# A change to a kernel

A Trainium2 kernel in raw Bass. Each change is traced through the code before it is run; then its result is given, and at the end why.

## The reference

~~~python
import numpy as np
import jax
import jax.numpy as jnp
def _softmax(x, axis=-1):
    return jax.nn.softmax(x, axis=axis)
def _gelu(x):
    return jax.nn.gelu(x, approximate=True)
def _silu(x):
    return jax.nn.silu(x)
def _sigmoid(x):
    return jax.nn.sigmoid(x)
def _layernorm(x, axis=-1, eps=1e-05):
    m = jnp.mean(x, axis=axis, keepdims=True)
    v = jnp.var(x, axis=axis, keepdims=True)
    return (x - m) / jnp.sqrt(v + eps)
def _scatter_add(tgt, idx, src, axis=0):
    return tgt.at[idx].add(src)
def _segment_sum(src, seg, n):
    return jax.ops.segment_sum(src, seg, n)
kernel_name = 'mk_adj_resnorm_d1_adj_r2_c253b2'
def setup_inputs(seed: int=0):
    np.random.seed(seed)
    _w = jnp.asarray
    def _rec_inputs():
        import jax
        import jax.numpy as jnp
        _gk = jax.random.key(seed)
        x = -0.0005207 + 1.001 * jax.random.normal(jax.random.fold_in(_gk, 1), (8192, 128), jnp.float32)
        _w = (1.0 + jnp.arange(8192, dtype=jnp.float32)) ** (-0.5)
        _w = _w / _w.mean()
        _pij = jnp.clip(0.00195312 * _w[:, None] * _w[None, :], 0.0, 1.0)
        _a = jax.random.uniform(jax.random.fold_in(_gk, 2), (8192, 8192)) < _pij
        adj = _a.astype(jnp.int32)
        return (x, adj)
    x, adj = _rec_inputs()
    def _L0_gnn_setup():
        import jax, jax.numpy as jnp
        import numpy as np
        ALPHA = 0.2
        MASK_VAL = -9000000000000000.0
        key = jax.random.key(seed)
        k1, k2, k3, k4 = jax.random.split(key, 4)
        N, Fin, Fout = (4096, 128, 128)
        h = jax.random.normal(k1, (N, Fin), dtype=jnp.float32)
        adj = jax.random.randint(k2, (N, N), 0, 2, dtype=jnp.int32)
        W = jax.random.normal(k3, (Fin, Fout), dtype=jnp.float32) * 0.06
        a = jax.random.normal(k4, (2 * Fout, 1), dtype=jnp.float32) * 0.06
        return {'h': h, 'adj': adj, 'W': W, 'a': a}
    _L0_gnn_all = _L0_gnn_setup()
    _L0_gnn_in = {k: v for k, v in _L0_gnn_all.items() if k in ('W', 'a')}
    del _L0_gnn_all
    return {'x': x, 'adj': adj, 'L0_gnn_W': _L0_gnn_in['W'], 'L0_gnn_a': _L0_gnn_in['a']}
def reference(x, adj, L0_gnn_W, L0_gnn_a):
    import jax
    import jax.numpy as jnp
    def _L0_gnn_ref(h, adj, W, a):
        import jax, jax.numpy as jnp
        import numpy as np
        ALPHA = 0.2
        MASK_VAL = -9000000000000000.0
        Fout = W.shape[1]
        Wh = h @ W
        a1, a2 = (a[:Fout, 0], a[Fout:, 0])
        e = (Wh @ a1)[:, None] + (Wh @ a2)[None, :]
        e = jnp.where(e > 0, e, ALPHA * e)
        e = jnp.where(adj > 0, e, MASK_VAL)
        attention = jax.nn.softmax(e, axis=1)
        h_prime = attention @ Wh
        return jax.nn.elu(h_prime)
    x = _layernorm(x + _L0_gnn_ref(x, adj, L0_gnn_W, L0_gnn_a), axis=-1)
    return x
_drawn_inputs = setup_inputs
def setup_inputs(seed=0):
    import zlib
    import numpy as np
    out = dict(_drawn_inputs(seed))
    spreads = {}
    factors = {}
    for name, (base, spread) in spreads.items():
        noise = np.random.default_rng([zlib.crc32(name.encode()), seed]).standard_normal(out[name].shape)
        drawn = base * np.exp(spread * noise) if base else spread * noise
        out[name] = jnp.asarray(drawn.astype(out[name].dtype))
    for name, factor in factors.items():
        out[name] = (out[name] * factor).astype(out[name].dtype)
    return out
~~~

## The kernel

This version passes the check below. Parts that the changes do not touch are left out, as marked.

~~~python
from contextlib import ExitStack
import concourse.bass as bass
from concourse import mybir
ALU = mybir.AluOpType
ACT = mybir.ActivationFunctionType
F32 = mybir.dt.float32
F16 = mybir.dt.float16
I32 = mybir.dt.int32
U8 = mybir.dt.uint8
F8 = mybir.dt.float8e4
AX = mybir.AxisListType
P = 128
LEAK = 0.2
LN_EPS = 1e-5
TINY = 1e-30
V_TOP = 16384.0
MASKED = -9e15
NARROW = 8.0
def gat_kernel(nc, x, adj, W, a, out):
    N, D = x.shape
    assert D == P and N % 512 == 0
    RB = 4
    GROUP = RB * P
    NG = N // GROUP
    NC = N // P
    UC = 2
    SC = 4
    SLABS = NC // SC
    RING = 4
    MB = 4
    KB = 2
    KL = 6
    TB = 2
    LATE_PAIRS = 10
    PAIR_LEAD = 4
    FIRST_SPLIT = 2
    SPLIT_BLOCKS = RB
    WARM = 10
    EARLY = 1
    DB = 4
    SIDE_BITS = ((0x01010101, 0x02020202), (0x04040404, 0x08080808))
    ODD_SCALE = 0.25
    STEEP = 1e30
    IB = 4
    PB = 4
    AHEAD = 2
    TAIL = PB
    PACK_LEAD = 5
    NORM_LEAD = 7
    FIRST_DMA = 16
    FIRST_LONG = 10
    PACK_RAMP, NORM_RAMP = SLABS + 4, SLABS + 5
    C1 = D + 1
    CW = D + 2
    X_FIRST = 10
    SP_LOADS = 20
    VQ = NC // SC
    SLAB = SC * GROUP
    with ExitStack() as ctx:
        def sb(name, shape, dt):
            return ctx.enter_context(nc.sbuf_tensor(name, shape, dt))
        def ps(name, shape, dt):
            return ctx.enter_context(nc.psum_tensor(name, shape, dt))
        def sem(name):
            return ctx.enter_context(nc.semaphore(name))
        slabs = sb("slabs", [P, RING * SLAB], I32)
        slab = [slabs[:, k * SLAB:(k + 1) * SLAB].rearrange("p (q h m) -> p q h m", q=2, h=2) for k in range(RING)]
        mask_bytes = [sb(f"mask{k}", [P, SLAB], U8) for k in range(MB)]
        mask = [m[:, :].rearrange("p (q m h) -> p q h m", q=2, h=2) for m in mask_bytes]
        mask_ints = [m[:, :].bitcast(I32).rearrange("p (q w) -> p q w", q=2) for m in mask_bytes]
        W8 = SLAB // 8
        packed = [sb(f"packed{k}", [P, W8], I32)[:, :] for k in range(KB)]
        values = sb("values", [P, NC * 4 * C1], F16)
        V = values[:, :].rearrange("p (c k w) -> p c k w", k=4, w=C1)
        s_row = sb("s_row", [P, N], F32)
        neg_t = sb("neg_t", [P, NC], F32)
# ... lines 77 to 86 left out
        assert 2 * PB * W4 <= NC * CW
        assert N <= RING * SLAB and 2 * N <= NC * 2 * C1
        adj_row = slabs[:, 0:N]
        cap = adj_row.bitcast(F32)
# ... lines 91 to 96 left out
        rest_part = rest_words[:, :].rearrange("p (r w) -> p r w", w=C1)
        assert SC == RB and 2 * SC * C1 >= 2 * GROUP
        def prods(m):
            room = (v_words[:, (m + 2) * QW:(m + 3) * QW] if m + 2 < VQ else
                    x_turned[:, :] if m + 2 == VQ else rest_words[:, :]
                    ).rearrange("p (k c w) -> p k c w", c=SC, w=C1)
            return [room[:, k] for k in range(room.shape[1])]
        spare = sb("spare", [P, 1], F32)
        neg_max = sb("neg_max", [P, 1], F32)
# ... lines 106 to 110 left out
        WIDE_Q = range(1, VQ)
        QW = SC * 2 * C1
        s_lines = sb("s_lines", [NC, P], F32)
        s_line = nc.dram_tensor("s_line", (NC, P), F32)
# ... lines 115 to 126 left out
        T_MAX, WH_MAX, T_MIN_NEG, T_NEG, T_NEG_LEAK, WH_INV, TO_TOP, TO_MEAN, RANGE, NARROW_F, TO_TOP_ODD = (
# ... lines 128 to 137 left out
        def pos_words(g, k):
            return (words if g else first_words)[:, k * W4:(k + 1) * W4]
        def neg_words(g, k):
            return pos_words(g, PB + k)
        def sides(words_of):
            return words_of.rearrange("p (c q w) -> p q c w", c=SC, q=2)
        neg_part, mix = (scratch[:, k * RB * C1:(k + 1) * RB * C1].rearrange("p (r w) -> p r w", w=C1)
                         for k in range(2))
# ... lines 146 to 155 left out
        veps = sb("veps", [P, RB], F32)
        rstd = sb("rstd", [P, RB], F32)
        psT = [ps(f"psT{k}", [P, GROUP], F32) for k in range(4)]
        turned = [psT[k][:, 0:GROUP // 2].bitcast(F16).rearrange("p (c m) -> p c m", c=SC) for k in range(TB)]
        turned_words = [psT[k][:, 0:GROUP // 2].bitcast(I32).rearrange("p (c w) -> p c w", c=SC) for k in range(TB)]
        swung = [m.bitcast(F16).rearrange("p (c w) -> p c w", c=SC) for m in swung_words]
        def by_dma(e):
            return e >= FIRST_DMA
        def pe_turns(e):
            return e + 1
        def dma_turns(e):
            k = e - FIRST_DMA
            return k % DB, k // DB + 1
        def turned_mask(n):
            e = n // 2
            if by_dma(e):
                return swung_words[dma_turns(e)[0]].rearrange("p (c w) -> p c w", c=SC)
            return turned_words[(pe_turns(e) - 1) % TB]
        def wait_turned(eng, e):
            if by_dma(e):
                slot, uses = dma_turns(e)
                eng.wait_ge(swung_landed[slot], 16 * uses)
            else:
                eng.wait_ge(psT_ready, pe_turns(e))
        def pack_slot(e):
            return e % KB if e < FIRST_LONG else KB + (e - FIRST_LONG) % KL
        def pack_slot_used_by(e):
            if e < FIRST_LONG:
                return e - KB
            return e - KL if e >= FIRST_LONG + KL else -1
        def turned_last(e):
            return max(d for d in range(e) if not by_dma(d) and pe_turns(d) == pe_turns(e) - TB)
        def pairs_ahead_of(p):
            return [e for e in range(1, NG * SLABS // 2)
                    if not by_dma(e) and (2 * e - 1 if e <= LATE_PAIRS else max(2 * LATE_PAIRS, 2 * e - PAIR_LEAD)) == p]
        def split_block(g, r):
            return g >= FIRST_SPLIT and r < SPLIT_BLOCKS
        def up_to(n, lead, ramp):
            return min(NG * SLABS, n + 1 + min(lead, AHEAD + max(0, n - ramp)))
        acc = [ps(f"acc{r}", [P, 512], F32) for r in range(RB)]
        neg_acc = [psT[r][:, :] for r in range(SPLIT_BLOCKS)]
        p_xt = [psT[2 * k][:, :] for k in range(2)]
        p_srow = psT[1][:, :]
        p_lines = acc[0][0:NC, 0:P]
        p_stat = acc[1][0:3, 0:P]
        p_tops = acc[2][:, 0:3]
        p_mean = psT[3][:, 0:D]
        p_wh = [[acc[2 * k][:, 0:2 * CW], acc[2 * k + 1][:, 0:2 * CW]] for k in range(2)]
        w_in_landed = sem("w_in_landed")
        a_in_landed = sem("a_in_landed")
        x_landed = [sem(f"x_landed{k}") for k in range(NG)]
        slab_landed = [sem(f"slab_landed{k}") for k in range(RING)]
        x_res_landed = sem("x_res_landed")
        swung_landed = [sem(f"swung_landed{k}") for k in range(DB)]
        out_stored = sem("out_stored")
        consts_ready = sem("consts_ready")
        wt_ready = sem("wt_ready")
        wt_copied = sem("wt_copied")
        mean_taken = sem("mean_taken")
        xt_ready = sem("xt_ready")
        xt_copied = sem("xt_copied")
        wh_ready = sem("wh_ready")
        wh_dve = sem("wh_dve")
        wh_act = sem("wh_act")
        lines_turned = sem("lines_turned")
        lines_ready = sem("lines_ready")
        lines_stored = sem("lines_stored")
        srow_landed = sem("srow_landed")
        srow_ready = sem("srow_ready")
        srow_copied = sem("srow_copied")
        gmax_ready = sem("gmax_ready")
        dve_step = sem("dve_step")
        pmax_in = sem("pmax_in")
        tops_turned = sem("tops_turned")
        tops_found = sem("tops_found")
        pmax_out = sem("pmax_out")
# ... lines 232 to 282 left out
        def path_of(eng):
            eng.wait_ge(narrow_ready, 1)
            return eng.value_load(narrow[0:1, 0:1], min_val=0, max_val=1)
        def load_slab(eng, n):
            g, m, k = n // SLABS, n % SLABS, n % RING
            for q in range(2):
                eng.dma_start(slab[k][:, q, :, :], adj_pairs[:, 2 * g + q, :, m * SC * P:(m + 1) * SC * P]
                              ).then_inc(slab_landed[k], 16)
        block = ctx.enter_context(nc.Block())
        @block.sync
        def _(sp):
# ... lines 294 to 304 left out
            with sp.If(path_of(sp) == 1):
# ... lines 306 to 309 left out
                sp.wait_ge(wt_ready, 3)
                for e in range(FIRST_DMA, NG * SLABS // 2):
                    if by_dma(e):
                        slot, uses = dma_turns(e)
# ... lines 314 to 317 left out
            with sp.Else():
                for k in range(RING):
                    sp.wait_ge(slab_landed[k], 32)
                sp.wait_ge(mask_ready, AHEAD)
                sp.dma_start(adj_row, adj_rows[:, 0, :]).then_inc(row_landed, 16)
                with sp.Fori(1, NC) as i:
# ... lines 324 to 333 left out
        def _(pool):
# ... lines 335 to 337 left out
            nc.gpsimd.affine_select(out=ident[:, :], in_=ident[:, :], compare_op=ALU.not_equal, fill=1.0,
                                    base=0, pattern=[[-1, P]], channel_multiplier=1).then_inc(consts_ready, 1)
            pool.wait_ge(consts_ready, 1)
            nc.gpsimd.tensor_copy(ident_h[:, :], ident[:, :]).then_inc(consts_ready, 1)
# ... lines 342 to 344 left out
            def products_of(m):
                cs = slice(m * SC, (m + 1) * SC)
                for prod, q in zip(prods(m), (q1, q2)):
                    nc.gpsimd.tensor_tensor(prod, wh[:, cs, 0:C1],
                                            q[:, cs].unsqueeze(2).broadcast_to([P, SC, C1]), ALU.mult
                                            ).then_inc(prod_ready, 1)
# ... lines 351 to 356 left out
            def rows(m):
                return m.unsqueeze(2).broadcast_to([P, RB, D])
            def number(k, shape):
                ap = numbers[:, k:k + 1]
                return ap.unsqueeze(2).broadcast_to(shape) if len(shape) == 3 else ap.broadcast_to(shape)
            tt = nc.gpsimd.tensor_tensor
            full, few = [P, RB, D], [P, RB]
            STEPS = 7
            def epilogue(g):
                base = 2 + g * STEPS
                n = [0]
                def chain(ins):
                    ins.then_inc(pool_step, 1)
                    n[0] += 1
                    pool.wait_ge(pool_step, base + n[0])
                pool.wait_ge(inverse_ready, 2 * g + 2)
                chain(tt(fill[:, :, :], mean_wh[:, :].unsqueeze(1).broadcast_to(full), rows(empty[:, :]), ALU.mult))
# ... lines 374 to 399 left out
                    tt(rstd[:, one], veps[:, one], numbers[:, 2:3], ALU.pow).then_inc(rstd_ready, 1)
            with pool.Else():
                pool.wait_ge(mv_ready, NG)
                tt(veps[:, :], mv[:, :, 1], number(1, few), ALU.add).then_inc(pool_step, 1)
                pool.wait_ge(pool_step, done + 1)
                tt(rstd[:, :], veps[:, :], number(2, few), ALU.pow).then_inc(rstd_ready, 1)
        @block.scalar
        def _(act):
            act.dma_start(w_in[:, 0:D], W).then_inc(w_in_landed, 16)
            act.dma_start(a_in[:, :], a.rearrange("(k p) o -> p (k o)", p=P),
                          allow_slow_non_contiguous=True).then_inc(a_in_landed, 16)
            def turn_x(g):
                act.wait_ge(xt_ready, g + 1)
                if g >= 2:
                    act.wait_ge(wh_ready, g - 1)
                nc.scalar.copy(x_t[g % 2][:, :], p_xt[g % 2]).then_inc(xt_copied, 1)
            def half_sign(n, q):
                if q == 0:
                    act.wait_ge(slab_landed[n], 32)
                ins = nc.scalar.activation(mask[n][:, q], slab[n][:, q], ACT.Sign)
                if q == 1:
                    ins.then_inc(mask_ready, 1)
            def keep_wh(g):
                act.wait_ge(wh_ready, g + 1)
                half = p_wh[g % 2][1].rearrange("p (c w) -> p c w", w=CW)
                nc.scalar.copy(wh[:, g * RB + 2:(g + 1) * RB, :], half).then_inc(wh_act, 1)
            turn_x(0)
            turn_x(1)
            keep_wh(0)
            for g in range(2, NG):
                turn_x(g)
                if g == 3:
                    act.wait_ge(srow_ready, 1)
                    nc.scalar.copy(s_row[:, 0:GROUP], p_srow).then_inc(srow_copied, 1)
                keep_wh(g - 1)
                if g == 9:
                    half_sign(0, 0)
                if g == 12:
                    half_sign(0, 1)
            keep_wh(NG - 1)
            act.wait_ge(lines_turned, 1)
            nc.scalar.copy(s_lines[:, :], p_lines).then_inc(lines_ready, 1)
            def normalize(n):
                act.wait_ge(slab_landed[n % RING], 32 * (n // RING + 1))
                if n >= MB:
                    act.wait_ge(pack_ready, n - MB + 1)
                nc.scalar.activation(mask[n % MB], slab[n % RING], ACT.Sign).then_inc(mask_ready, 1)
            def load_next(n):
                if SP_LOADS <= n < NG * SLABS - RING:
                    act.wait_ge(mask_ready, n + 1)
                    load_slab(act, n + RING)
            normalize(1)
            act.wait_ge(bias_ready, 2)
            nc.scalar.activation(q1[:, :], neg_t[:, :], ACT.Exp, bias=stat[:, T_NEG], scale=-1.0).then_inc(q_ready, 1)
            nc.scalar.activation(q2[:, :], neg_t[:, :], ACT.Exp, bias=stat[:, T_NEG_LEAK], scale=-LEAK).then_inc(q_ready, 1)
            def factors():
                act.wait_ge(z_ready, 2)
                nc.scalar.activation(alpha[:, :], zmin[:, :], ACT.Exp).then_inc(q_ready, 1)
                nc.scalar.activation(beta[:, :], zmax[:, :], ACT.Exp, scale=-1.0).then_inc(q_ready, 1)
            def high_values(m):
                if m == 0:
                    act.wait_ge(qs_ready, 4)
                if m - 2 in WIDE_Q:
                    act.wait_ge(low_parts, m - 1)
                for k, q in enumerate((q1, q2)):
                    if m in WIDE_Q and k < len(prods(m)):
                        act.wait_ge(prod_ready, 2 * (m - WIDE_Q[0]) + k + 1)
                        ins = nc.scalar.copy(V[:, m * SC:(m + 1) * SC, 2 * k, :], prods(m)[k])
                    else:
                        for c in range(m * SC, (m + 1) * SC):
                            ins = nc.scalar.activation(V[:, c, 2 * k, :], wh[:, c, 0:C1], ACT.Copy, scale=q[:, c:c + 1])
                    ins.then_inc(high_act, 1)
            act.wait_ge(xt_ready, NG)
            high_values(0)
            def compare(g, m, n):
                if n >= IB:
                    act.wait_ge(pos_ready, 2 * (n - IB + 1))
                for c in range(SC // 2, SC):
                    ins = nc.scalar.activation(above[m % IB][:, c * GROUP:(c + 1) * GROUP],
                                               s_row[:, g * GROUP:(g + 1) * GROUP], ACT.Relu,
                                               bias=steep_t[:, m * SC + c:m * SC + c + 1], scale=STEEP)
                ins.then_inc(above_act, 1)
            act.wait_ge(srow_copied, 1)
            act.wait_ge(steep_ready, 1)
            def evacuate(g):
                if type(g) is not int or g > 0:
                    act.wait_ge(total_ready, g)
                for r in range(RB):
                    if r < RB - 1:
                        act.wait_ge(sums_done, (RB - 1) * g + r + 1)
                    else:
                        act.wait_ge(slab_used, SLABS * g + SLABS)
                    i = g * RB + r
                    below = neg_acc[r][:, C1:2 * C1] if split_block(g, r) else acc[r][:, 2 * C1:3 * C1]
                    nc.scalar.activation(neg_part[:, r, :], below, ACT.Copy, scale=beta[:, i:i + 1]).then_inc(part_ready, 1)
                    nc.scalar.activation(rest_part[:, r, :], acc[r][:, C1:2 * C1], ACT.Copy,
                                         scale=alpha[:, i:i + 1]).then_inc(part_ready, 1)
            def elu(g):
                act.wait_ge(h_ready, g + 1)
                nc.scalar.activation(hpos[:, :, :], h[:, :, :], ACT.Relu).then_inc(elu_parts, 1)
                nc.scalar.activation(hneg[:, :, :], h[:, :, :], ACT.Relu, scale=-1.0).then_inc(elu_parts, 1)
                act.wait_ge(elu_parts, 3 * g + 2)
                nc.scalar.activation(hneg[:, :, :], hneg[:, :, :], ACT.Exp, scale=-1.0).then_inc(elu_parts, 1)
            def store(g):
                act.wait_ge(y_ready, g + 1)
                act.dma_start(out_rows[:, bass.ds(g * RB, RB), :], y_out[:, :, :]).then_inc(out_stored, 16)
            def load_res(g):
                if type(g) is not int or g > 0:
                    act.wait_ge(res_ready, g)
                act.dma_start(x_res[:, :, :], x_rows[:, bass.ds(g * RB, RB), :]).then_inc(x_res_landed, 16)
            def group(g, first):
                if g == 1:
                    act.wait_ge(srow_landed, 16)
                for m in range(SLABS):
                    if first and m:
                        high_values(m)
                    if first and m == 3:
                        factors()
                    if m == 9 and not first:
                        elu(g - 1)
                    if m == 1 and g > 1:
                        store(g - 2)
                    if m == 3 and not first:
                        evacuate(g - 1)
                        load_res(g - 1)
                    compare(g, m, g * SLABS + m)
                    n = g * SLABS + m
                    for i in range(up_to(n - 1, NORM_LEAD, NORM_RAMP), up_to(n, NORM_LEAD, NORM_RAMP)):
                        normalize(i)
                        load_next(i - 1)
            def general_rows(i):
                act.wait_ge(scores_ready, i + 1)
                nc.scalar.activation(score, score, ACT.Exp, bias=neg_max[:, 0:1]).then_inc(probs_ready, 1)
            def general_group(g):
                load_res(g)
                for r in range(RB):
                    general_rows(g * RB + r)
                elu(g)
                store(g)
            def lower_sums(r):
                act.wait_ge(sums_done, (RB - 1) * (NG - 1) + r + 1)
                i = (NG - 1) * RB + r
                below = neg_acc[r][:, C1:2 * C1] if split_block(NG - 1, r) else acc[r][:, 2 * C1:3 * C1]
                nc.scalar.activation(neg_part[:, r, :], below, ACT.Copy, scale=beta[:, i:i + 1]).then_inc(part_ready, 1)
                nc.scalar.activation(rest_part[:, r, :], acc[r][:, C1:2 * C1], ACT.Copy,
                                     scale=alpha[:, i:i + 1]).then_inc(part_ready, 1)
            def lower_exp(r):
                act.wait_ge(tail_h, r + 1)
                nc.scalar.activation(hneg[:, r, :], h[:, r, :], ACT.Relu, scale=-1.0).then_inc(tail_exp, 1)
                act.wait_ge(tail_exp, 2 * r + 1)
                nc.scalar.activation(hneg[:, r, :], hneg[:, r, :], ACT.Exp, scale=-1.0).then_inc(tail_exp, 1)
            def last_group(g):
                for r in range(RB):
                    act.wait_ge(last_step, 2 * RB + r + 1)
                    nc.scalar.activation(hneg[:, r, :], hneg[:, r, :], ACT.Exp).then_inc(elu_parts, 1)
                for r in range(0, RB, 2):
                    act.wait_ge(y_ready, g + r + 2)
                    act.dma_start(out_rows[:, g * RB + r:g * RB + r + 2, :], y_out[:, r:r + 2, :]).then_inc(out_stored, 16)
            with act.If(path_of(act) == 1):
                group(0, True)
                for g in range(1, NG):
                    group(g, False)
                store(NG - 2)
                load_res(NG - 1)
                act.wait_ge(total_ready, NG - 1)
# ... lines 565 to 578 left out
        def _(dve):
            chained = [0]
            def link(ins):
                ins.then_inc(dve_step, 1)
                chained[0] += 1
                dve.wait_ge(dve_step, chained[0])
# ... lines 585 to 588 left out
            nc.vector.tensor_copy(w_in[:, D + 1:CW], p_srow[:, 0:1]).then_inc(wt_copied, 1)
            def pack(n):
                e = n // 2
                pair = packed[pack_slot(e)]
                low, high = mask_ints[n % MB][:, 0, :], mask_ints[n % MB][:, 1, :]
                dve.wait_ge(mask_ready, n + 1)
                if n % 2 == 0:
                    if pack_slot_used_by(e) >= 0:
                        wait_turned(dve, pack_slot_used_by(e))
                    nc.vector.scalar_tensor_tensor(pair, high, 1, low, ALU.logical_shift_left,
                                                   ALU.bitwise_or).then_inc(pack_ready, 1)
                else:
                    dve.wait_ge(pack_ready, n)
                    nc.vector.scalar_tensor_tensor(pair, low, 2, pair, ALU.logical_shift_left,
                                                   ALU.bitwise_or).then_inc(join_step, 1)
                    dve.wait_ge(join_step, e + 1)
                    nc.vector.scalar_tensor_tensor(pair, high, 3, pair, ALU.logical_shift_left,
                                                   ALU.bitwise_or).then_inc(pack_ready, 1)
            def compare(g, c0, m):
                for c in range(SC // 2):
                    ins = nc.vector.tensor_scalar(above[m % IB][:, c * GROUP:(c + 1) * GROUP],
                                                  s_row[:, g * GROUP:(g + 1) * GROUP],
                                                  neg_t[:, c0 + c:c0 + c + 1], 255.0, ALU.is_gt, ALU.mult)
                ins.then_inc(above_dve, 1)
            def keep_wh(g):
                dve.wait_ge(wh_ready, g + 1)
                half = p_wh[g % 2][0].rearrange("p (c w) -> p c w", w=CW)
                nc.vector.tensor_copy(wh[:, g * RB:g * RB + 2, :], half).then_inc(wh_dve, 1)
            def largest_wh(g):
                dve.wait_ge(wh_dve, g + 1)
                dve.wait_ge(wh_act, g + 1)
                nc.vector.tensor_reduce(gmax[:, g:g + 1], wh[:, g * RB:(g + 1) * RB, 0:D], AX.XY, ALU.max,
                                        apply_absolute_value=True).then_inc(gmax_ready, 1)
            for g in range(NG):
                keep_wh(g)
                largest_wh(g)
                if g == 3:
                    dve.wait_ge(wh_dve, 1)
                    dve.wait_ge(wh_act, 1)
                    link(nc.vector.tensor_scalar(neg_t[:, 0:EARLY * SC], wh[:, 0:EARLY * SC, D], -1.0, None, ALU.mult))
                if g == 11:
                    dve.wait_ge(srow_copied, 1)
                    compare(0, 0, 0)
                if g == 13:
                    pack(0)
            nc.vector.tensor_reduce(stat[:, 0:1], wh[:, :, D], AX.X, ALU.max).then_inc(pmax_in, 1)
            nc.vector.tensor_reduce(stat[:, 2:3], wh[:, :, D], AX.X, ALU.min, negate=True).then_inc(pmax_in, 1)
            dve.wait_ge(gmax_ready, NG)
            nc.vector.tensor_reduce(stat[:, 1:2], gmax[:, :], AX.X, ALU.max).then_inc(pmax_in, 1)
            nc.vector.tensor_scalar(steep_t[:, :], wh[:, :, D], STEEP, None, ALU.mult).then_inc(steep_ready, 1)
            link(nc.vector.tensor_scalar(neg_t[:, EARLY * SC:], wh[:, EARLY * SC:, D], -1.0, None, ALU.mult))
            dve.wait_ge(tops_turned, 1)
            nc.vector.tensor_reduce(tops[:, :], p_stat, AX.X, ALU.max).then_inc(tops_found, 1)
            dve.wait_ge(pmax_out, 1)
            link(nc.vector.tensor_copy(stat[:, 3:6], p_tops))
            nc.vector.tensor_scalar(stat[:, T_NEG], stat[:, T_MAX], -1.0, None, ALU.mult).then_inc(bias_ready, 1)
            nc.vector.tensor_scalar(stat[:, T_NEG_LEAK], stat[:, T_MAX], -LEAK, None, ALU.mult).then_inc(bias_ready, 1)
            link(nc.vector.tensor_scalar(wh_max[:, :], stat[:, WH_MAX], TINY, None, ALU.max))
            link(nc.vector.reciprocal(stat[:, WH_INV], wh_max[:, :]))
            nc.vector.tensor_scalar(stat[:, TO_TOP_ODD], stat[:, WH_INV], V_TOP * ODD_SCALE, None, ALU.mult)
            link(nc.vector.tensor_scalar(stat[:, TO_TOP], stat[:, WH_INV], V_TOP, None, ALU.mult))
            link(nc.vector.tensor_scalar(wh[:, :, D], wh[:, :, D], 0.0, wh_max[:, 0:1], ALU.mult, ALU.add))
            dve.wait_ge(q_ready, 2)
            for odd, top in ((0, TO_TOP), (1, TO_TOP_ODD)):
                for q in (q1, q2):
                    cols = q[:, :].rearrange("p (d k c) -> p k d c", k=2, c=SC)[:, odd]
                    nc.vector.tensor_scalar(cols, cols, stat[:, top], None, ALU.mult).then_inc(qs_ready, 1)
            dve.wait_ge(qs_ready, 4)
            def low_values(m):
                cs = slice(m * SC, (m + 1) * SC)
                for k, q in enumerate((q1, q2)):
                    dve.wait_ge(high_act, 2 * m + k + 1)
                    if m in WIDE_Q and k < len(prods(m)):
                        ins = nc.vector.tensor_tensor(V[:, cs, 2 * k + 1, :], prods(m)[k], V[:, cs, 2 * k, :], ALU.subtract)
                    else:
                        for c in range(m * SC, (m + 1) * SC):
                            ins = nc.vector.scalar_tensor_tensor(V[:, c, 2 * k + 1, :], wh[:, c, 0:C1], q[:, c:c + 1],
                                                                 V[:, c, 2 * k, :], ALU.mult, ALU.subtract)
                ins.then_inc(low_parts, 1)
            def take_mean():
                dve.wait_ge(wt_ready, 3)
                nc.vector.tensor_scalar(mean_wh[:, :], p_mean, stat[:, TO_MEAN], None, ALU.mult).then_inc(mean_taken, 1)
            def row_factors():
                nc.vector.tensor_scalar(z08[:, :], wh[:, :, D + 1], stat[:, T_MAX], 1.0 - LEAK, ALU.add,
                                        ALU.mult).then_inc(z_step, 1)
                dve.wait_ge(z_step, 1)
                nc.vector.tensor_scalar(zmin[:, :], z08[:, :], 0.0, None, ALU.min).then_inc(z_ready, 1)
                nc.vector.tensor_scalar(zmax[:, :], z08[:, :], 0.0, None, ALU.max).then_inc(z_ready, 1)
            link(nc.vector.tensor_tensor(stat[:, RANGE], stat[:, T_MAX], stat[:, T_MIN_NEG], ALU.add))
            nc.vector.tensor_scalar(stat[:, TO_MEAN], stat[:, WH_INV], 1.0 / N, None, ALU.mult).then_inc(dve_step, 1)
# ... lines 679 to 683 left out
            def split(g, n):
                dve.wait_ge(above_dve, n + 1)
                dve.wait_ge(above_act, n + 1)
                wait_turned(dve, n // 2)
                if n >= PB:
                    dve.wait_ge(slab_used, n - PB + 1)
                for q in range(2):
                    nc.vector.scalar_tensor_tensor(sides(pos_words(g, n % PB))[:, q], turned_mask(n), SIDE_BITS[n % 2][q],
                                                   sides(above_words[n % IB])[:, q], ALU.bitwise_and,
                                                   ALU.bitwise_and).then_inc(pos_ready, 1)
            def rest(g, n):
                for q in range(2):
                    dve.wait_ge(pos_ready, 2 * n + q + 1)
                    ins = nc.vector.scalar_tensor_tensor(sides(neg_words(g, n % PB))[:, q], turned_mask(n),
                                                         SIDE_BITS[n % 2][q], sides(pos_words(g, n % PB))[:, q],
                                                         ALU.bitwise_and, ALU.bitwise_xor)
                ins.then_inc(neg_ready, 1)
# ... lines 701 to 704 left out
                    upper = nc.vector.scalar_tensor_tensor(mix[:, r, :], acc[r][:, 0:C1], alpha[:, i:i + 1],
                                                           neg_part[:, r, :], ALU.mult, ALU.add)
                    if split_block(g, r):
                        upper.then_inc(mix_half, 1)
                        dve.wait_ge(mix_half, (g - FIRST_SPLIT) * SPLIT_BLOCKS + r + 1)
                        nc.vector.scalar_tensor_tensor(mix[:, r, :], neg_acc[r][:, 0:C1], beta[:, i:i + 1],
                                                       mix[:, r, :], ALU.mult, ALU.add).then_inc(mix_ready, 1)
                    else:
                        upper.then_inc(mix_ready, 1)
            def total(g):
                dve.wait_ge(mix_ready, RB * g + RB)
                nc.vector.tensor_tensor(mix[:, :, :], mix[:, :, :], rest_part[:, :, :], ALU.add).then_inc(total_ready, 1)
                dve.wait_ge(total_ready, g + 1)
            def invert(g):
                dve.wait_ge(mix_ready, RB * g + RB)
                nc.vector.tensor_scalar(empty[:, :], mix[:, :, D], 0.0, None, ALU.is_equal).then_inc(inverse_ready, 1)
                nc.vector.scalar_tensor_tensor(den[:, :], mix[:, :, D], 0.0, mix[:, :, D], ALU.is_equal,
                                               ALU.add).then_inc(den_ready, 1)
                dve.wait_ge(den_ready, g + 1)
                nc.vector.reciprocal(rden[:, :], den[:, :]).then_inc(inverse_ready, 1)
            def statistics(g):
                dve.wait_ge(res_ready, g + 1)
                for r in range(RB):
                    nc.vector.bn_stats(bn[:, r, :], h[:, r, :]).then_inc(bn_done, 1)
            def aggregate():
                for r in range(RB):
                    ins = nc.vector.bn_aggr(mv[:, r, :], bn[:, r, :])
                ins.then_inc(mv_ready, 1)
            def group(g, first, last=False):
                for m in range(SLABS):
                    n = g * SLABS + m
                    if m == 2 and not first:
                        combine(g - 1)
                    if m == 11 and not first:
                        dve.wait_ge(bn_done, RB * g)
                    if not first:
                        split(g, n)
                    if m + 1 < SLABS:
                        compare(g, (m + 1) * SC, m + 1)
                    elif not last:
                        if first:
                            dve.wait_ge(srow_landed, 16)
                        compare(g + 1, 0, 0)
                    for i in range(up_to(n - 1, PACK_LEAD, PACK_RAMP), up_to(n, PACK_LEAD, PACK_RAMP)):
                        pack(i)
                    if first:
                        if m:
                            low_values(m)
                        split(g, n)
                    rest(g, n)
                    if first and m == 0:
                        row_factors()
                    if first and m == SLABS - 1:
                        take_mean()
                    if not first:
                        if m == 2:
                            total(g - 1)
                        if m == 3:
                            invert(g - 1)
                        if m == 10:
                            statistics(g - 1)
                        if m == 11:
                            aggregate()
            def general_turns(i, first, out_of):
                with dve.Fori(0, NC // RB) as q:
                    dve.wait_ge(turn_ready, i * (NC // RB) + q + 1)
                    out_of(q).then_inc(turn_copied, 1)
            def general_rows(i):
                step = 3 * i
                dve.wait_ge(row_landed, 16 * (i + 1))
                nc.vector.tensor_scalar(cap, adj_row, 0.0, -0.5, ALU.is_gt, ALU.add)
                nc.vector.tensor_scalar(leaky[:, :], t_row, wh[:, bass.ds(i, 1), D + 1], None,
                                        ALU.add).then_inc(score_step, 1)
                dve.wait_ge(score_step, step + 1)
                nc.vector.scalar_tensor_tensor(leaky[:, :], leaky[:, :], LEAK, leaky[:, :], ALU.mult,
                                               ALU.max).then_inc(score_step, 1)
                dve.wait_ge(score_step, step + 2)
                nc.vector.scalar_tensor_tensor(score, cap, -2.0 * MASKED, leaky[:, :], ALU.mult,
                                               ALU.min).then_inc(score_step, 1)
                dve.wait_ge(score_step, step + 3)
                nc.vector.tensor_reduce(neg_max[:, :], score, AX.X, ALU.max, negate=True).then_inc(scores_ready, 1)
                general_turns(i + 1, False, lambda q: nc.vector.tensor_copy(x_t[0][:, :], p_xt[0]))
            def general_sums(g):
                for r in range(RB):
                    i = g * RB + r
                    general_rows(i)
                    dve.wait_ge(sums_ready, i + 1)
                    nc.vector.tensor_copy(mix[:, r, :], acc[0][:, 0:C1]).then_inc(mix_ready, 1)
            def general_group(g):
                general_sums(g)
                invert(g)
                statistics(g)
                dve.wait_ge(bn_done, RB * g + RB)
                nc.vector.tensor_copy(spare[:, :], neg_max[:, :])
                aggregate()
            tail = [0]
            def mark(ins):
                ins.then_inc(tail_step, 1)
                tail[0] += 1
                return tail[0]
            def finish(r, b, e):
                ahead, behind = r < RB, 0 <= b < RB
# ... lines 807 to 816 left out
                if behind:
                    dve.wait_ge(tail_exp, 2 * b + 2)
                    raised = mark(nc.vector.scalar_tensor_tensor(hpos[:, b, :], hneg[:, b, :], -1.0, h[:, b, :],
                                                                 ALU.add, ALU.max))
                if ahead:
                    dve.wait_ge(tail_step, upper)
# ... lines 823 to 851 left out
                if ahead:
                    dve.wait_ge(tail_step, max(scaled, filled))
                    nc.vector.tensor_scalar(h[:, r, :], fill[:, r, :], rscale[:, one], None, ALU.mult).then_inc(tail_h, 1)
                if e >= 0:
# ... lines 856 to 860 left out
            def last_group(g):
# ... lines 862 to 873 left out
                for r in range(RB):
                    dve.wait_ge(last_step, RB + r + 1)
                    nc.vector.tensor_scalar(hneg[:, r, :], h[:, r, :], 0.0, None, ALU.min).then_inc(last_step, 1)
                for r in range(RB):
                    dve.wait_ge(elu_parts, 3 * g + r + 1)
                    nc.vector.scalar_tensor_tensor(hpos[:, r, :], hneg[:, r, :], -1.0, h[:, r, :],
                                                   ALU.add, ALU.max).then_inc(last_step, 1)
                dve.wait_ge(x_res_landed, 16 * (g + 1))
                for r in range(RB):
# ... lines 883 to 919 left out
        def _(pe):
# ... lines 921 to 925 left out
            def turn_x(g):
                pe.wait_ge(x_landed[g], 16)
                if g >= 2:
                    pe.wait_ge(xt_copied, g - 1)
                for r in range(RB):
                    ins = nc.tensor.transpose(p_xt[g % 2][:, r * P:(r + 1) * P], x_nat[g][:, r, :], ident[:, :])
                ins.then_inc(xt_ready, 1)
            def project_x(g):
                pe.wait_ge(xt_copied, g + 1)
                if g >= 2:
                    pe.wait_ge(wh_dve, g - 1)
                    pe.wait_ge(wh_act, g - 1)
                for r in range(RB):
                    ins = mm(p_wh[g % 2][r // 2][:, (r % 2) * CW:(r % 2 + 1) * CW], x_t[g % 2][:, r * P:(r + 1) * P],
                             w_in[:, :], start=True, stop=True)
                ins.then_inc(wh_ready, 1)
            def turn_s():
                pe.wait_ge(wh_dve, 1)
                pe.wait_ge(wh_act, 1)
                for r in range(RB):
                    ins = nc.tensor.transpose(p_srow[:, r * P:(r + 1) * P], wh[:, r, D + 1:CW].broadcast_to([P, P]),
                                              ident[:, :])
                ins.then_inc(srow_ready, 1)
# ... lines 949 to 962 left out
            project_x(NG - 1)
            pe.wait_ge(wh_dve, NG)
            pe.wait_ge(wh_act, NG)
            pe.wait_ge(xt_copied, NG)
            nc.tensor.transpose(p_lines, wh[:, :, D + 1], ident[:, :]).then_inc(lines_turned, 1)
            pe.wait_ge(srow_copied, 1)
            EARLY_SUMS = NC // 2
            SUMS_AHEAD = 4
            def sum_values(chunks):
                for c in chunks:
                    ins = mm(p_mean, ones[:, :], wh[:, c, 0:D], start=(c == 0), stop=(c == NC - 1))
                if chunks[-1] == NC - 1:
                    ins.then_inc(wt_ready, 1)
            def transposes(e):
                pe.wait_ge(pack_ready, 2 * e + 2)
                if e >= TB:
                    pe.wait_ge(neg_ready, 2 * turned_last(e) + 2)
                for c in range(SC):
                    ins = nc.tensor.transpose(turned[(pe_turns(e) - 1) % TB][:, c, :],
                                              packed[pack_slot(e)].bitcast(F16)[:, c * P:(c + 1) * P], ident_h[:, :])
                ins.then_inc(psT_ready, 1)
            def one_block(g, m, pos, neg, c, r, start, stop):
# ... lines 985 to 987 left out
                ins = mm(acc[r][:, 0:2 * C1], pos[:, at:at + P], values_of[:, 0:2, :],
                         start=start, stop=stop and apart, skip_group_check=True)
                if apart:
                    return mm(neg_acc[r][:, 0:2 * C1], neg[:, at:at + P], values_of[:, 2:4, :],
                              start=start, stop=stop, skip_group_check=True)
                for k in (2, 3):
                    ins = mm(acc[r][:, 2 * C1:3 * C1], neg[:, at:at + P], values_of[:, k, :],
                             start=False, stop=stop and k == 3, skip_group_check=True)
                return ins
            def last_products(g):
                for r in range(RB):
                    for m in range(SLABS - TAIL, SLABS):
                        if r == 0:
                            pe.wait_ge(neg_ready, g * SLABS + m + 1)
                        pos, neg = (pick(g, m % PB).bitcast(F8) for pick in (pos_words, neg_words))
                        for c in range(SC):
                            ins = one_block(g, m, pos, neg, c, r, False, m == SLABS - 1 and c == SC - 1)
                    ins.then_inc(sums_done, 1)
            def products(g, m, taken):
                pos, neg = (pick(g, m % PB).bitcast(F8) for pick in (pos_words, neg_words))
                by_chunk = [(c, r) for c in range(SC) for r in range(RB)]
                by_block = [(c, r) for r in range(RB) for c in range(SC)]
                begins, ends = m == 0, m == SLABS - 1
                for c, r in by_block if begins or ends else by_chunk:
                    start, stop = begins and c == 0, ends and c == SC - 1
                    if start and taken is not None:
                        pe.wait_ge(mix_ready, taken + r)
                    ins = one_block(g, m, pos, neg, c, r, start, stop)
                    if stop and r < RB - 1:
                        ins.then_inc(sums_done, 1)
                ins.then_inc(slab_used, 1)
            def step(p):
                g, m = p // SLABS, p % SLABS
                if p + AHEAD < SLABS and EARLY_SUMS + p * SC < NC:
                    sum_values(range(EARLY_SUMS + p * SC, EARLY_SUMS + (p + 1) * SC))
                for e in pairs_ahead_of(p):
                    transposes(e)
                if p < SLABS:
                    pe.wait_ge(low_parts, p + 1)
                pe.wait_ge(neg_ready, p + 1)
                products(g, m, RB * g - RB + 1 if g and m == 0 else None)
            QUADS = NC // RB
            def general_t():
                for q in range(QUADS):
                    if q:
                        pe.wait_ge(turn_copied, q)
                    for k in range(RB):
                        c = q * RB + k
                        ins = nc.tensor.transpose(p_xt[0][:, k * P:(k + 1) * P],
                                                  neg_t[:, c:c + 1].broadcast_to([P, P]), ident[:, :])
                    ins.then_inc(turn_ready, 1)
            def general_rows(i):
                pe.wait_ge(probs_ready, i + 1)
                for q in range(QUADS):
                    pe.wait_ge(turn_copied, (i + 1) * QUADS + q)
                    for k in range(RB):
                        c = q * RB + k
                        ins = nc.tensor.transpose(p_xt[0][:, k * P:(k + 1) * P], score[:, c * P:(c + 1) * P],
                                                  ident[:, :])
                    ins.then_inc(turn_ready, 1)
                    pe.wait_ge(turn_copied, (i + 1) * QUADS + q + 1)
                    if q == 0 and not (type(i) is int and i == 0):
                        pe.wait_ge(mix_ready, i)
                    for k in range(RB):
                        c = q * RB + k
                        ins = mm(acc[0][:, 0:C1], x_t[0][:, k * P:(k + 1) * P], wh[:, c, 0:C1],
                                 start=(c == 0), stop=(c == NC - 1))
                ins.then_inc(sums_ready, 1)
# ... lines 1056 to 1063 left out
            with pe.If(path == 1):
                for p in range(NG * SLABS - TAIL):
                    step(p)
                last_products(NG - 1)
# ... lines 1068 to 1074 left out
_INS = ["x", "adj", "L0_gnn_W", "L0_gnn_a"]
def kernel(**inputs):
# ... lines 1077 to 1082 left out
    for name in _INS:
        a = _np.ascontiguousarray(inputs[name])
        arrays[f"in_{name}_dram"] = a
        args.append(nc.dram_tensor(f"in_{name}_dram", a.shape, _mybir.dt.from_np(a.dtype), kind="ExternalInput").ap())
    shape = inputs["x"].shape
    args.append(nc.dram_tensor("out_0_dram", shape, _mybir.dt.float32, kind="ExternalOutput").ap())
    gat_kernel(nc, *args)
    r = _run(nc, [arrays], core_ids=[0])
    return r.results[0]["out_0_dram"]
~~~

## The check

Each version is built for the chip and then run in the instruction-level simulator with its race detector on. The run must end, and the outputs must be finite and agree with the reference within bounds. A version can fail by a data race, a semaphore race, a deadlock, NaN or inf, wrong values, a read of memory that it has not written, or a refusal by the build. The simulator fills memory that was never written with NaN and refuses most reads of bytes that still belong to an earlier tile.

## Change 1, to the kernel above

~~~diff
--- before.py
+++ after.py
@@ -36,7 +36,7 @@
     FIRST_SPLIT = 2
     SPLIT_BLOCKS = RB
     WARM = 10
-    EARLY = 1
+    EARLY = 2
     DB = 4
     SIDE_BITS = ((0x01010101, 0x02020202), (0x04040404, 0x08080808))
     ODD_SCALE = 0.25
@@ -190,8 +190,8 @@
                     if not by_dma(e) and (2 * e - 1 if e <= LATE_PAIRS else max(2 * LATE_PAIRS, 2 * e - PAIR_LEAD)) == p]
         def split_block(g, r):
             return g >= FIRST_SPLIT and r < SPLIT_BLOCKS
-        def up_to(n, lead, ramp):
-            return min(NG * SLABS, n + 1 + min(lead, AHEAD + max(0, n - ramp)))
+        def up_to(n, lead, ramp, base=AHEAD):
+            return min(NG * SLABS, n + 1 + min(lead, base + max(0, n - ramp)))
         acc = [ps(f"acc{r}", [P, 512], F32) for r in range(RB)]
         neg_acc = [psT[r][:, :] for r in range(SPLIT_BLOCKS)]
         p_xt = [psT[2 * k][:, :] for k in range(2)]
@@ -434,9 +434,12 @@
                 keep_wh(g - 1)
                 if g == 9:
                     half_sign(0, 0)
-                if g == 12:
+                if g == 11:
                     half_sign(0, 1)
+                if g == 13:
+                    half_sign(1, 0)
             keep_wh(NG - 1)
+            half_sign(1, 1)
             act.wait_ge(lines_turned, 1)
             nc.scalar.copy(s_lines[:, :], p_lines).then_inc(lines_ready, 1)
             def normalize(n):
@@ -448,7 +451,7 @@
                 if SP_LOADS <= n < NG * SLABS - RING:
                     act.wait_ge(mask_ready, n + 1)
                     load_slab(act, n + RING)
-            normalize(1)
+            normalize(2)
             act.wait_ge(bias_ready, 2)
             nc.scalar.activation(q1[:, :], neg_t[:, :], ACT.Exp, bias=stat[:, T_NEG], scale=-1.0).then_inc(q_ready, 1)
             nc.scalar.activation(q2[:, :], neg_t[:, :], ACT.Exp, bias=stat[:, T_NEG_LEAK], scale=-LEAK).then_inc(q_ready, 1)
@@ -524,7 +527,7 @@
                         load_res(g - 1)
                     compare(g, m, g * SLABS + m)
                     n = g * SLABS + m
-                    for i in range(up_to(n - 1, NORM_LEAD, NORM_RAMP), up_to(n, NORM_LEAD, NORM_RAMP)):
+                    for i in range(up_to(n - 1, NORM_LEAD, NORM_RAMP, AHEAD + 1), up_to(n, NORM_LEAD, NORM_RAMP, AHEAD + 1)):
                         normalize(i)
                         load_next(i - 1)
             def general_rows(i):
@@ -623,12 +626,14 @@
                 keep_wh(g)
                 largest_wh(g)
                 if g == 3:
-                    dve.wait_ge(wh_dve, 1)
-                    dve.wait_ge(wh_act, 1)
+                    dve.wait_ge(wh_dve, 2)
+                    dve.wait_ge(wh_act, 2)
                     link(nc.vector.tensor_scalar(neg_t[:, 0:EARLY * SC], wh[:, 0:EARLY * SC, D], -1.0, None, ALU.mult))
-                if g == 11:
+                if g == 8:
                     dve.wait_ge(srow_copied, 1)
                     compare(0, 0, 0)
+                if g == 11:
+                    compare(0, SC, 1)
                 if g == 13:
                     pack(0)
             nc.vector.tensor_reduce(stat[:, 0:1], wh[:, :, D], AX.X, ALU.max).then_inc(pmax_in, 1)
@@ -739,7 +744,9 @@
                         dve.wait_ge(bn_done, RB * g)
                     if not first:
                         split(g, n)
-                    if m + 1 < SLABS:
+                    if first and m == 0:
+                        pass
+                    elif m + 1 < SLABS:
                         compare(g, (m + 1) * SC, m + 1)
                     elif not last:
                         if first:
~~~

### Trace

1. Hunks in order.
 - `EARLY = 2`: the width of the early `neg_t` write and the start of the late one.
 - `up_to(..., base=AHEAD)`: new default argument; DVE calls keep base 2.
 - ACT prologue: `half_sign(0, 1)` moves from g 12 to g 11, `half_sign(1, 0)` is added at g 13 and `half_sign(1, 1)` after `keep_wh(NG - 1)`. These touch `slab[1]`, `mask[1]`, `mask_ready`.
 - `normalize(1)` becomes `normalize(2)`: `slab[2]`, `mask[2]`.
 - ACT group loop: base `AHEAD + 1`.
 - DVE prologue: the waits rise to 2, `compare(0, 0, 0)` moves from g 11 to g 8, and `compare(0, SC, 1)` is added at g 11 (`above[1]`, `neg_t`, `above_dve`).
 - DVE group: the compare is skipped for `first and m == 0`.
 Constants: N=8192, GROUP=512, NG=16, NC=64, SLABS=16, RING=MB=IB=PB=4, AHEAD=2, NORM_RAMP=21, PACK_RAMP=20.

2. Early `neg_t`. The write covers `neg_t[:, 0:8]` from `wh[:, 0:8, D]`. Chunks 0..3 belong to group 0 and 4..7 to group 1; each group is half DVE (`wh_dve`) and half ACT (`wh_act`). Is a wait of 2 enough? `keep_wh(1)` makes each count 2, and `largest_wh(3)` has already waited for 4 on both. The late write is `neg_t[:, EARLY * SC:]`, so columns 8..63 follow with no gap or overlap. Column D of `wh` is overwritten with `wh_max` only later, after the late write's `link`. The write and the waits agree.

3. `compare(0, 0, 0)` at g 8. Could `srow_copied` be unavailable and stall DVE while ACT needs it? `largest_wh(8)` waits `wh_act >= 9`; ACT does `keep_wh(8)` in its iteration 9, after its iteration 3, which copies `s_row[:, 0:GROUP]`. That copy was therefore already issued ahead on ACT, and the explicit wait still orders the data. No cycle arises.

4. `compare(0, SC, 1)` at g 11. With c0=4 it reads `neg_t[:, 4]` and `neg_t[:, 5]`, which exist only because EARLY is 2; `link` waited on `dve_step` after that write, which matters because the Trainium skill says VectorE's drain does not make a same-engine read-after-write safe. It writes `above[1][:, 0:1024]`; ACT writes columns 1024..2047 in its own `compare`. The removed call at m=0 was `compare(0, (0+1)*4, 1)`, the same arguments. `above_dve`: 1 at g 8, 2 at g 11, 3 at m=1, so `split(0, 0)` waits 1, `split(0, 1)` waits 2, each matching its tile. For later groups `first` is false and the old branch runs; in group 0, m=15 still goes to the `elif not last` arm with its `srow_landed` wait.
 Does `above[1]` share bytes with a prologue buffer? Its declaration is in the left-out lines, so that is not shown; `above[0]` was already written in the prologue.

5. ACT sign order. Increments of `mask_ready`: `half_sign(0, 1)` gives 1, `half_sign(1, 1)` gives 2, `normalize(2)` gives 3. All are on one in-order queue, and count k+1 means slab k is finished. `half_sign(1, 0)` waits `slab_landed[1] >= 32`, both halves of the slab; `half_sign(1, 1)` relies on that same wait. The masks are separate `sb` tensors and slot 1 has no earlier reader.
 Can the wait at g 13 deadlock? It holds `keep_wh(13)` onward only if slab 1's load depends on them. The SP loads are in left-out lines; the general branch waits all four `slab_landed` at 32 before its own DMA, so the four initial loads are issued outside it. Slots 0..3 are free at that time, so no slot wait is needed. Their order beside the `lines_ready` store is not visible.

6. ACT lead, counted by hand. n=0: `up_to(-1)` = -1+1+3 = 3 and `up_to(0)` = 4, so `normalize(3)` runs; 0, 1, 2 were done before. n=1 gives 4, n=2 gives 5. Middle: n=21 gives up to 25, n=22 up to 27, n=25 up to 33, n=26 up to 34. n=255 gives min(256, ...) = 256. The range has no hole, so `load_next(i - 1)` is called for each index from 20 that matters; slab i is loaded at `load_next(i-4)`, in the call beside `normalize(i-3)`, ahead of its use.

7. Does the larger lead deadlock against pack? `normalize(i)` waits `pack_ready >= i-3`, so pack(i-4). At n=1, `normalize(4)` needs pack(0), issued at DVE g 13. At n=2, `normalize(5)` needs pack(1); DVE's group loop starts at pack(2), so pack(1) must precede it, in a left-out line as before. At n=3, `normalize(6)` needs pack(2), from DVE iteration 0. In general for n ≤ 21 it needs pack(n-1), which DVE does in iteration n-3. On the ramp: n=22 needs pack(22), DVE iteration 20 (20+2); n=23 needs pack(24), iteration 21; n=24 needs pack(26), iteration 22; n=25 needs pack(28), iteration 23; n=26 needs pack(29), iteration 24. DVE is always at least two iterations behind, and those need only `above_act` from ACT compares already issued. ACT's `compare(n)` waits `pos_ready >= 2*(n-3)`, also earlier. No cycle closes.

8. Overwrite of `mask[i % 4]`. pack(i-4) completes its last read before raising `pack_ready`; an even pack reads `low` and `high` in its one counted instruction. So `mask[2]` reused by `normalize(6)` is safe after pack(2).
 SP and ACT reloading of slots uses `mask_ready >= n+1` in the printed `load_next`; the order of counts is unchanged.

9. General branch: `sp.wait_ge(mask_ready, AHEAD)` still asks for 2, yet `normalize(2)` now reads `slab[2]` and finishes at count 3; `adj_row` spans all four slabs (8192 words). Is this a race? It matters only if `path_of` gives 0. Scores: Wh has deviation about 0.06*sqrt(128)=0.68, times 0.06*sqrt(128) gives 0.46; a range over 8192 rows of about 3.6 is under NARROW 8. The narrow branch runs and that DMA is not executed. Moreover DVE waits `q_ready >= 2`, which ACT raises after `normalize(2)`, before the printed RANGE step.

10. Operands: no new operand kinds; the same Sign, is_gt and u8 forms as before. No PSUM access is added.

11. Forecast: every count traced agrees. The riskiest new access is `compare(0, SC, 1)` reading `neg_t[:, 4:6]`, closed by `EARLY = 2` with the waits of 2 and the `link`. Residual risk lies in the unseen placement of `above` and the order of the SP loads, and in the general branch not reached by these inputs. A pass is expected.

Verdict before the run: it passes the check (chance of passing: 88 in 100).

### Result

The version passed the check.

## Why change 1 passed

A near version read memory that it had not written, or went out of bounds:

~~~text
RuntimeError: Attempt to read data for sbuf tensor mask3 (id: 10) accessed memory that's uninitialized
~~~

From that version to this one:

~~~diff
--- before.py
+++ after.py
@@ -191,6 +191,6 @@
         def split_block(g, r):
             return g >= FIRST_SPLIT and r < SPLIT_BLOCKS
-        def up_to(n, lead, ramp):
-            return min(NG * SLABS, n + 1 + min(lead, AHEAD + max(0, n - ramp)))
+        def up_to(n, lead, ramp, base=AHEAD):
+            return min(NG * SLABS, n + 1 + min(lead, base + max(0, n - ramp)))
         acc = [ps(f"acc{r}", [P, 512], F32) for r in range(RB)]
         neg_acc = [psT[r][:, :] for r in range(SPLIT_BLOCKS)]
@@ -528,5 +528,5 @@
                     compare(g, m, g * SLABS + m)
                     n = g * SLABS + m
-                    for i in range(up_to(n - 1, NORM_LEAD, NORM_RAMP), up_to(n, NORM_LEAD, NORM_RAMP)):
+                    for i in range(up_to(n - 1, NORM_LEAD, NORM_RAMP, AHEAD + 1), up_to(n, NORM_LEAD, NORM_RAMP, AHEAD + 1)):
                         normalize(i)
                         load_next(i - 1)
~~~

The easiest break is the seam between the ACT prologue and the group loop. `mask_ready` is one running count, and `pack(n)` takes `mask_ready >= n + 1` to mean that slab n is done; this rule comes from the code. The prologue now raises it to 3: slabs 0 and 1 by `half_sign`, slab 2 by `normalize(2)`. The loop must therefore begin at 3. With `AHEAD + 1`, `up_to(-1)` is 3 and `up_to(0)` is 4, so trip 0 runs `normalize(3)`, the fourth increment.

The near version kept base 2. There `up_to(-1)` is 2 and `up_to(0)` is 3, so trip 0 ran `normalize(2)` a second time. The count reached 4 with `mask[3]` untouched; `normalize(3)` came only on trip 1, as the fifth increment. DVE's `pack(3)`, issued on its trip 1, waits for 4, passes, and reads `mask_ints[3]`. That matches the message naming `mask3` as uninitialized. The message does not name the reader, so `pack(3)` is the likely one; it is the first printed read of that buffer.

Before the change, `half_sign` for slab 0 and `normalize(1)` left the count at 2, and base 2 started the loop at 2.

On a chip. No chip run of this version is shown, and a pass in the simulator leaves that open.

The trace in hindsight. The forecast was right. Step 6 decided it: bounds 3 and 4 on trip 0, so `normalize(3)` follows slabs 0, 1 and 2 with no repeat; step 5 supplies the counts 1, 2, 3. Recounted, the numbers hold. One clause of step 7 is too strong: the DVE iterations do not need only `above_act` from ACT, since `pack` also waits for `mask_ready` and `low_values` for `high_act`. The ACT calls that raise those counts were issued earlier too, so its conclusion stands.

Step 11 ranked `compare(0, SC, 1)` riskiest, while the near version failed at the normalize seam, which the trace had already closed. Step 4 left the `above` declaration open, step 5 the order of the initial loads, and step 7 took `pack(1)` from left-out lines; the pass settles these for this simulated run. The general branch in step 9 was set aside by an estimate of the score range and by the `q_ready` wait that precedes the RANGE step; nothing printed shows it run.

To carry over. When a prologue takes over one more item of a loop whose consumer waits on a running count, evaluate the loop's first range by hand: a repeated item raises the count for a buffer that is not yet written.
